# A change to a kernel

A Trainium2 kernel in raw Bass. Each change is traced through the code before it is run; then its result is given, and at the end why.

## The inputs

From the reference program:

~~~python
kernel_name = 'mk_cond_seq_d1_seqx_r2_a3c5b6'
~~~

The reference program's inputs, by name, type and shape:

~~~text
x: float32 [2, 2048, 576]
cond_1152: float32 [2, 576]
L0_cond_w_mod: float32 [576, 3456]
L0_cond_b_mod: float32 [3456]
L0_cond_w_qkv: float32 [576, 1728]
L0_cond_b_qkv: float32 [1728]
L0_cond_g_q: float32 [36]
L0_cond_g_k: float32 [36]
L0_cond_w_proj: float32 [576, 576]
L0_cond_b_proj: float32 [576]
L0_cond_w1: float32 [576, 2304]
L0_cond_b1: float32 [2304]
L0_cond_w2: float32 [2304, 576]
L0_cond_b2: float32 [576]
~~~

## The kernel

This version passes the check below. Parts that the changes do not touch are left out, as marked.

~~~python
import concourse.bass as bass
import numpy as np
from concourse import mybir
from contextlib import ExitStack
F32 = mybir.dt.float32
F32R = mybir.dt.float32r
F16 = mybir.dt.float16
BF16 = mybir.dt.bfloat16
I32 = mybir.dt.int32
ALU = mybir.AluOpType
ACT = mybir.ActivationFunctionType
AX = mybir.AxisListType
B, N, H = 2, 2048, 576
NH = 16
HD = H // NH
MLP = 4 * H
EPS = 1e-6
P = 128
KF = H // P
KT = H - KF * P
KC = KF + 1
CH = 512
TPC = CH // P
NCH = N // CH
NT = N // P
GH = 4
NG = NH // GH
GW = GH * HD
QK = 2 * GH
VW = 2 * HD + 1
VP = VW + 1
RW = HD + 1
RP = RW + 1
SW = 3 * HD + 1
SP = 112
FT = MLP // P
HALF = H // 2
WS = 64.0
STEPS = NT // 2
UNITS = GH * NCH
# ... lines 41 to 46 stand in the diff
    shape[axis] = n
    return v.broadcast_to(shape)
class Cut:
    def __init__(self, w, bias, out, cols, thirds=False):
        self.w, self.bias, self.out, self.cols, self.thirds = w, bias, out, cols, thirds
    def part(self, p0, p1, slot, c0):
        row = self.out[p0:p1, slot, :]
# ... lines 54 to 58 left out
class Cutter:
    PIECE = KC * H
    STAGE = PIECE + 2 * H
    def __init__(self, nc, ctx, tag, stage, mats, w2=None, w2s=None):
        sem = lambda n: ctx.enter_context(nc.semaphore(tag + n))
        self.nc, self.mats, self.w2, self.w2s = nc, mats, w2, w2s
# ... lines 65 to 70 left out
        self.count = len(self.pieces) + len(self.lots)
# ... lines 72 to 85 left out
    def load(self, sp, n):
        s = n % self.bufs
        if n >= self.bufs:
            sp.wait_ge(self.low, n - self.bufs + 1)
        if n >= len(self.pieces):
            a, m, words, _, _ = self.lot(n)
            sp.dma_start(words.rearrange("p (f n) -> p f n", n=H),
                         self.w2[a * P:(a + m) * P, :].rearrange("(f p) n -> p f n", p=P)).then_inc(self.landed[s], 16)
            return
        m, c0 = self.pieces[n]
        sp.dma_start(self.staged(s)[:, 0:KF, :], m.w[0:KF * P, c0:c0 + H].rearrange("(k p) n -> p k n", p=P)).then_inc(self.landed[s], 16)
        for half in range(2):
            sp.dma_start(self.staged(s)[half * KT:(half + 1) * KT, KF, :], m.w[KF * P:H, c0:c0 + H]).then_inc(self.landed[s], 16)
        if m.bias is not None:
            for row in (64, 96):
                sp.dma_start(self.biases[row:row + 1, s, :], m.bias[c0:c0 + H].unsqueeze(0)).then_inc(self.landed[s], 16)
    def wait_landed(self, eng, n):
        eng.wait_ge(self.landed[n % self.bufs], 16 * sum(self.loads(q) for q in range(n % self.bufs, n + 1, self.bufs)))
    def cut_high(self, act, n):
        self.wait_landed(act, n)
        if n >= len(self.pieces):
            _, _, words, high, _ = self.lot(n)
            act.activation(high, words, ACT.Copy, scale=WS).then_inc(self.high, 1)
            return
        (m, c0), s = self.pieces[n], n % self.bufs
        x = self.staged(s)
        for k in range(KF):
            act.activation(m.part(0, P, k, c0), m.grouped(x[:, k, :]), ACT.Copy, scale=WS)
        act.activation(m.part(0, KT, 8, c0), m.grouped(x[0:KT, KF, :]), ACT.Copy, scale=WS)
        if m.bias is not None:
            act.wait_ge(self.blank, 1)
            act.activation(m.part(0, KT, 9, c0), m.grouped(x[0:KT, KF, :]), ACT.Copy, scale=WS)
            act.activation(m.part(64, 65, 9, c0), m.grouped(self.biases[64:65, s, :]), ACT.Copy, scale=WS)
            act.activation(self.bias_hi[96:97, s, :], self.biases[96:97, s, :], ACT.Copy, scale=WS)
        act.activation(self.tails[KT:P, s, :], x[KT:P, KF, :], ACT.Copy, scale=WS).then_inc(self.high, 1)
# ... lines 121 to 124 left out
    def cut_low(self, dve, n):
        def lower(out, src, hi):
            return self.nc.vector.scalar_tensor_tensor(out=out, in0=src, scalar=WS, in1=hi, op0=ALU.mult, op1=ALU.subtract)
        self.wait_landed(dve, n)
        dve.wait_ge(self.high, n + 1)
        if n >= len(self.pieces):
            _, _, words, high, low = self.lot(n)
            lower(low, words, high).then_inc(self.low, 1)
            return
        (m, c0), s = self.pieces[n], n % self.bufs
        x = self.staged(s)
        for k in range(KF):
            lower(m.part(0, P, KF + k, c0), m.grouped(x[:, k, :]), m.part(0, P, k, c0))
        last = lower(m.part(KT, P, 8, c0), m.grouped(x[KT:P, KF, :]), m.grouped(self.tails[KT:P, s, :]))
        if m.bias is not None:
            last = lower(m.part(96, 97, 9, c0), m.grouped(self.biases[96:97, s, :]), m.grouped(self.bias_hi[96:97, s, :]))
        last.then_inc(self.low, 1)
def modulation(nc, keep, c, w_mod, b_mod, g_q, g_k, b2, gates_dram, w_qkv):
    with ExitStack() as ctx:
        sb = lambda n, s, d: ctx.enter_context(nc.sbuf_tensor(n, s, d))
        sem = lambda n: ctx.enter_context(nc.semaphore(n))
# ... lines 146 to 150 left out
        rows = sb("rows", [B, 4, KC * P], F32)
# ... lines 152 to 159 left out
        cutter = Cutter(nc, ctx, "q_", sb("stage", [P, 3, Cutter.STAGE], F32), [w_qkv])
# ... lines 161 to 164 left out
        ident_zero, gates_ready, gates_stored = sem("ident_zero"), sem("gates_ready"), sem("gates_stored")
# ... lines 166 to 183 left out
        def _(act):
# ... lines 185 to 187 left out
            act.dma_start(gain2[:, 1, :], bcast(g_k, 0, P)).then_inc(small_loaded, 16)
            act.wait_ge(zeroed, 1)
            act.wait_ge(c_loaded, 16 * 2 * B)
            act.activation(eT[:, :, :], cT[:, :, :], ACT.Exp, scale=-1.0).then_inc(exp_ready, 1)
            for n in range(cutter.count):
                cutter.cut_high(act, n)
        @block.gpsimd
# ... lines 195 to 215 stand in the diff
            dve.wait_ge(exp_ready, 1)
            nc.vector.tensor_scalar_add(rT[:, :, :], eT[:, :, :], 1.0).then_inc(silu_step, 1)
            dve.wait_ge(silu_step, 1)
            nc.vector.reciprocal(eT[:, :, :], rT[:, :, :]).then_inc(silu_step, 1)
            dve.wait_ge(silu_step, 2)
            nc.vector.tensor_tensor(sT[:, :, :], cT[:, :, :], eT[:, :, :], ALU.mult).then_inc(silu_ready, 1)
# ... lines 222 to 273 left out
def split_products(xhi, xlo, w, tokens, cols, bias=True):
    for k in range(KF):
        yield xhi[:, k, tokens], w[:, k, cols]
        yield xhi[:, k, tokens], w[:, KF + k, cols]
        yield xlo[:, k, tokens], w[:, k, cols]
    yield xhi[:, KF, tokens], w[:, 8, cols]
    if bias:
# ... lines 281 to 287 stand in the diff
        xf = x.rearrange("b n h -> (b n) h")
        mv = sb("mv", [P, TPC, 2], F32)
# ... lines 290 to 292 left out
        total = sb("total", [P, TPC * QK], F32)
# ... lines 294 to 300 left out
        txc = sb("txc", [P, QK, HD], F32)
        ttotal = sb("ttotal", [P, QK], F32)
# ... lines 303 to 311 stand in the diff
            size = lambda tensors: sum(-(-int(np.prod(shape[1:])) * (2 if d == F16 else 4) // 32) * 32 for _, shape, d in tensors)
            pad = max(map(size, sets)) - size(sets[-1])
# ... lines 314 to 329 left out
        sq = raw[:, :, 0:2 * GW]
        ps = ctx.enter_context(nc.psum_tensor("at_ps", [P, 8, 512], F32))
# ... lines 332 to 338 stand in the diff
        xt_ready, aff_ready, xhi_ready, xlo_ready = sem("xt"), sem("aff"), sem("xhi"), sem("xlo")
        qkv_ready, raw_ready = sem("qkv"), sem("raw")
        v_ready, total_ready, xc_ready, sq_ready, ssq_ready, msq_ready, hrstd_ready = (
            sem("v"), sem("total"), sem("xc"), sem("sq"), sem("ssq"), sem("msq"), sem("hrstd"))
# ... lines 343 to 349 stand in the diff
        g_scores, g_max, g_diag, g_row, g_done = sem("g_scores"), sem("g_max"), sem("g_diag"), sem("g_row"), sem("g_done")
        block = ctx.enter_context(nc.Block())
        @block.sync
        def _(sp):
            with sp.Fori(0, B) as b:
                with sp.Fori(0, NCH) as j:
                    J = b * NCH + j
                    sp.wait_ge(y_ready, J + 1)
                    sp.wait_ge(x_loaded, 16 * J + 16)
# ... lines 359 to 368 stand in the diff
                v = v32[:, bass.ds(part * NT, NT), h, :]
                gate = lambda n: pool.tensor_tensor(pgate[:, n:n + 1], keep.eps[:, 0:1], keep.eps[:, 0:1], ALU.add)
                pool.wait_ge(pv_done, done * STEPS + 1)
# ... lines 372 to 374 left out
                pool.wait_ge(vh_ready, it * GH + h + 1)
                gate(1)
                pool.tensor_tensor(v16[:, h % 2, :, RW:VW], v, v16[:, h % 2, :, 0:HD], ALU.subtract).then_inc(head_ready, 1)
            with pool.Fori(0, B) as b:
# ... lines 379 to 384 left out
                for j in range(NCH):
                    C = b * NCH + j
# ... lines 387 to 393 left out
                with pool.Fori(0, NG - 1) as g:
                    it = b * NG + g
                    for h in range(GH):
                        for qc in range(NCH):
                            X = (b * (NG - 1) + g) * NT + h * NCH + qc
# ... lines 399 to 410 left out
        def _(act):
# ... lines 412 to 418 left out
            def tile_high(X):
                act.wait_ge(t_yg, X)
                act.wait_ge(t_tq, X)
                act.copy(tstk[:, :, 1:1 + HD], txc[:, :, :]).then_inc(t_high, 1)
            def tile_high_again():
                act.copy(tstk[:, 0:GH, 1 + 2 * HD:SW], txc[:, 0:GH, :])
                act.copy(tstk[:, GH:QK, 1 + HD:1 + 2 * HD], txc[:, GH:QK, :]).then_inc(t_high, 1)
            def tile_store(X, part, tile):
                act.wait_ge(t_tq, X + 1)
                act.copy(qkT[0:SW, bass.ds(part * QK, QK), bass.ds(tile * P, P)],
# ... lines 429 to 436 stand in the diff
                    if s == LAG and not first:
                        keep_oT(unit)
                    act.wait_ge(scores_ready, n + 1)
                    act.wait_ge(pv_done, n + 1 - NP + 1 if not first or s >= NP else unit * STEPS + 1)
# ... lines 441 to 444 left out
                    X, part = cut
# ... lines 446 to 460 left out
            with act.Fori(0, B) as b:
# ... lines 462 to 500 left out
                def group(g, part, cut):
                    it = b * NG + g
                    X = (b * (NG - 1) + g) * NT
# ... lines 504 to 516 left out
        def _(dve):
            def low_parts(unit, u, first=False, cut=None):
                for s in range(STEPS):
                    n, X = unit * STEPS + s, cut
                    if cut is not None and s == 3:
                        dve.wait_ge(t_raw, X + 1)
                        nc.vector.tensor_reduce(ttotal[:, :], traw[:, :, :], AX.X, ALU.add).then_inc(t_total, 1)
                    if cut is not None and s == 7:
                        dve.wait_ge(t_rstd, X + 1)
                        nc.vector.scalar_tensor_tensor(out=txc[:, :, :], in0=txc[:, :, :], scalar=HD ** 0.5, in1=bcast(tssq[:, 1, :], 2, HD),
                                                       op0=ALU.mult, op1=ALU.mult).then_inc(t_yn, 1)
# ... lines 528 to 535 stand in the diff
                        tile_low(X)
                    if s == 3:
                        dve.wait_ge(t_total, X + 1)
                        dve.wait_ge(t_high, 2 * X + 1)
                        nc.vector.scalar_tensor_tensor(out=txc[:, :, :], in0=bcast(ttotal[:, :], 2, HD), scalar=-1.0 / HD, in1=traw[:, :, :],
                                                       op0=ALU.mult, op1=ALU.add).then_inc(t_xc, 1)
                    if s == 5:
                        dve.wait_ge(t_sq, X + 1)
                        nc.vector.tensor_reduce(tssq[:, 0, :], traw[:, :, :], AX.X, ALU.add).then_inc(t_ssq, 1)
                    if s == 7:
                        dve.wait_ge(t_yn, X + 1)
                        nc.vector.tensor_tensor(txc[:, 0:GH, :], txc[:, 0:GH, :], bcast(keep.gain[:, :], 1, GH), ALU.mult).then_inc(t_yg, 1)
            def tile_low(X):
                dve.wait_ge(t_high, 2 * X)
# ... lines 550 to 570 stand in the diff
            with dve.Fori(0, B) as b:
                xt = lambda j, i: xin[:, bass.ds((j % 2) * TPC + i, 1), :].rearrange("p a n -> p (a n)")
                def stats_of(J, j):
                    dve.wait_ge(x_loaded, 16 * (J + 2))
# ... lines 575 to 592 left out
                def low_x(J, j):
                    for k in range(KC):
                        rows = P if k < KF else KT
# ... lines 596 to 614 left out
                for j in range(NCH + 1):
# ... lines 616 to 631 left out
                    if j >= 1:
# ... lines 633 to 640 left out
                        part = stk[:, a, :, :, :]
# ... lines 642 to 648 left out
                def group(g, part, cut):
                    it = b * NG + g
                    X = (b * (NG - 1) + g) * NT
                    with dve.If(dve_unsafe > 0):
                        with dve.Fori(0, GH * NT) as n:
# ... lines 654 to 660 left out
                            nc.vector.tensor_copy(qkT[0:1, bass.ds(part * QK + h, 1), bass.ds(i * P, P)].rearrange("p a n -> p (a n)"),
                                                  ps[0:1, 4, 0:P]).then_inc(g_done, 1)
                        dve.nop()
                    low_parts(it * UNITS, 0, True, X if cut else None)
                    with dve.Fori(1, UNITS) as u:
# ... lines 666 to 672 stand in the diff
        @block.tensor
        def _(pe):
            def scores(unit, part, h, qc, s):
                pe.wait_ge(exp_done, unit * STEPS + s + 1)
# ... lines 677 to 682 left out
            def sums(unit, h, s):
                pe.wait_ge(plo_ready, unit * STEPS + s + 1)
                for a in range(2):
# ... lines 686 to 689 left out
                    last = nc.tensor.matmul(acc[0:RW, bass.ds((unit % 2) * CH, CH)],
                                            vr[:, h % 2, 2 * s + a, 0:RW],
# ... lines 692 to 704 stand in the diff
                    pe.wait_ge(t_evac, X + 1)
                for n in some:
# ... lines 707 to 717 left out
            def transposes(b, j):
                for i in range(TPC):
                    C = b * NCH + j
                    if i == 0:
# ... lines 722 to 728 stand in the diff
                    for e in range(QK):
                        last = nc.tensor.transpose(tq_bank(i)[0:SW, e * P:(e + 1) * P], stk[:, j % 2, i, e, 0:SW], keep.ident16[:, :])
                    last.then_inc(tq_ready, 1)
            pe_unsafe = pe.value_load(keep.unsafe[0:1, 0:1], min_val=0, max_val=1)
# ... lines 733 to 738 stand in the diff
                            last = nc.tensor.transpose(ps[:, 4 + k % 2, i * P:(i + 1) * P], y[:, i, k * P:(k + 1) * P], keep.ident[:, :])
                        last.then_inc(xt_ready, 1)
                def products(j, tiles):
                    C = b * NCH + j
# ... lines 743 to 767 left out
                def group(g, part, cut):
                    it = b * NG + g
# ... lines 770 to 775 left out
                    with pe.If(pe_unsafe > 0):
# ... lines 777 to 782 stand in the diff
                                                        qkT[0:RW, bass.ds(part * QK + GH + h, 1), c * CH:(c + 1) * CH].rearrange("p a n -> p (a n)"),
# ... lines 784 to 786 left out
                            nc.tensor.matmul(ps[0:1, 4, 0:P], keep.ones16[:, 0:1], diag[:, :], start=True, stop=True).then_inc(g_row, 1)
                        pe.wait_ge(g_done, (it + 1) * GH * NT)
                        pe.nop()
                    def attend(h, qc, first=False):
                        u = h * NCH + qc
                        unit, X = it * UNITS + u, X0 + u
                        if first:
                            keys_ready()
                        for s in range(STEPS):
# ... lines 796 to 807 stand in the diff
                                pe.wait_ge(t_raw, X + 1)
# ... lines 809 to 813 left out
                    for s in range(STEPS - LAG, STEPS):
                        sums((it + 1) * UNITS - 1, GH - 1, s)
# ... lines 816 to 835 stand in the diff
        aff = sb("aff", [P, 2, CH], F32)
        ohi = sb("ohi", [P, KC, CH], F16)
        olo = sb("olo", [P, KC, CH], F16)
# ... lines 839 to 844 left out
        w1 = sb("w1", [P, 9, MLP], F16)
        w2s = sb("w2s", [P, 2, FT, H], F16)
        b1col = sb("b1col", [P, FT], F32)
        cutter = Cutter(nc, ctx, "m_", hid[:, :, :, :].rearrange("p a f n -> p a (f n)").bitcast(F32),
                        [Cut(w_proj, b_proj, wp, H), Cut(w1_in, None, w1, MLP)], w2, w2s)
        ps = ctx.enter_context(nc.psum_tensor("ml_ps", [P, 8, 512], F32))
# ... lines 851 to 879 stand in the diff
                             xf[bass.ds(J * CH, CH), :].rearrange("(i p) n -> p i n", p=P)).then_inc(x_loaded, 16)
            def store(J):
# ... lines 882 to 896 stand in the diff
                             x1[:, ((CHUNKS - 1) % 2) * TPC + i, :]).then_inc(stored, 16)
            sp.wait_ge(stored, 16 * (CHUNKS + TPC))
        @block.gpsimd
        def _(pool):
            pool.wait_ge(gates_loaded, 16)
            with pool.Fori(0, CHUNKS) as J:
# ... lines 903 to 907 left out
                for i in range(TPC):
                    row = x1[:, bass.ds((J % 2) * TPC + i, 1), :].rearrange("p a n -> p (a n)")
                    last = pool.tensor_tensor(row, row, gates[:, bass.ds(J // NCH, 1), 2, :].rearrange("p a n -> p (a n)"), ALU.add)
# ... lines 911 to 920 stand in the diff
                    act.wait_ge(xt_ready, n + 1)
# ... lines 922 to 924 left out
                    act.activation(aff[:, k % 2, :], tr_bank(k), ACT.Identity, bias=col(2), scale=col(3)).then_inc(aff_ready, 1)
                    act.wait_ge(aff_ready, n + 1)
                    act.copy(xhi[:, k, :], aff[:, k % 2, :]).then_inc(xhi_ready, 1)
            def gelus(J, f0, f1):
                for f in range(f0, f1):
                    m = J * FT + f
                    act.wait_ge(up_ready, m + 1)
# ... lines 932 to 957 stand in the diff
                gate = gates[:, bass.ds(J // NCH, 1), v, :].rearrange("p a (h n) -> p (a h) n", h=2)
                nc.vector.tensor_tensor(part[:, i % 2, :].rearrange("p (h n) -> p h n", h=2), pair(i), gate, ALU.mult).then_inc(pair_taken, 1)
                dve.wait_ge(pair_taken, r + 1)
                nc.vector.tensor_tensor(row, row, part[:, i % 2, :], ALU.add).then_inc(after, 1)
            def project(J, r0):
                dve.wait_ge(x_loaded, 16 * (J + 1))
# ... lines 964 to 967 left out
                row = lambda i: x1[:, bass.ds((J % 2) * TPC + i, 1), :].rearrange("p a n -> p (a n)")
# ... lines 969 to 983 left out
            def low_x(J, ks=range(KC)):
                for k in ks:
                    rows = P if k < KF else KT
                    dve.wait_ge(xhi_ready, J * KC + k + 1)
                    nc.vector.tensor_tensor(xlo[0:rows, k, :], aff[0:rows, k % 2, :], xhi[0:rows, k, :], ALU.subtract).then_inc(xlo_ready, 1)
            def hidden(J, f0, f1):
                for f in range(f0, f1):
                    m = J * FT + f
                    dve.wait_ge(gelu_done, m + 3)
                    nc.vector.tensor_copy(hhi[:, f, :], g32[:, f % 2, :]).then_inc(hhi_ready, 1)
                    dve.wait_ge(hhi_ready, m + 1)
                    nc.vector.tensor_tensor(hlo[:, f, :], g32[:, f % 2, :], hhi[:, f, :], ALU.subtract).then_inc(hlo_ready, 1)
# ... lines 996 to 1001 left out
            nc.vector.memset(olo[64:P, KF, :], 1.0)
# ... lines 1003 to 1010 stand in the diff
            for n in range(BEFORE_X1, BEFORE_XN):
                cutter.cut_low(dve, n)
            low_x(0)
            for n in range(BEFORE_XN, cutter.count):
                cutter.cut_low(dve, n)
# ... lines 1016 to 1024 stand in the diff
            down(CHUNKS - 1, TPC + 2 * TPC * (CHUNKS - 1))
        @block.tensor
        def _(pe):
            def transposes(src, J, k, ready):
# ... lines 1029 to 1050 stand in the diff
                    pe.wait_ge(pair_taken, r - 1)
                ops = list(ops)
# ... lines 1053 to 1061 left out
            def up(J, f0, f1):
                if f0 == 0:
                    pe.wait_ge(xlo_ready, KC * (J + 1) + 1)
                for f in range(f0, f1):
                    m = J * FT + f
                    piece = ((f + 1) * P - 1) // H
                    if piece > (f * P - 1) // H:
                        pe.wait_ge(cutter.low, piece + 2)
                    pe.wait_ge(gelu_done, m + 1)
                    ops = list(split_products(xhi, xlo, w1, slice(0, CH), slice(f * P, (f + 1) * P), bias=False))
                    for n, (xs, w) in enumerate(ops):
                        last = nc.tensor.matmul(up_bank(f), w, xs, start=(n == 0), stop=(n == len(ops) - 1))
                    last.then_inc(up_ready, 1)
            def down(J, r0, turn=False):
                pe.wait_ge(cutter.low, cutter.count)
                pe.wait_ge(hlo_ready, FT * (J + 1) + 2)
                for i in range(TPC):
                    t = slice(i * P, (i + 1) * P)
                    by_token(i, r0 + i, False, ((l, w) for f in range(FT) for l, w in (
# ... lines 1081 to 1094 stand in the diff
            down(CHUNKS - 1, TPC + 2 * TPC * (CHUNKS - 1))
class Keep:
    def __init__(self, ctx, nc):
# ... lines 1098 to 1104 stand in the diff
        self.gate = sb("gate", [P, 24], F32)
        self.ones16 = sb("ones16", [P, 1], F16)
        self.gain = sb("gain", [P, HD], F32)
# ... lines 1108 to 1120 stand in the diff
    import numpy as _np
    import concourse.bacc as _bacc
# ... lines 1123 to 1130 left out
    o_dram = nc.dram_tensor("attention_out", (B, N, H), F32, kind="Internal").ap()
    gates_dram = nc.dram_tensor("gates_row", (B * 3 * H,), F32, kind="Internal").ap()
    dit_block(nc, *args, out, o_dram, gates_dram)
    return _run(nc, [arrays], core_ids=[0]).results[0]["out_0"]
~~~

## The check

Each version is built for the chip and then run in the instruction-level simulator with its race detector on. The run must end, and the outputs must be finite and agree with the reference within bounds. A version can fail by a data race, a semaphore race, a deadlock, NaN or inf, wrong values, a read of memory that it has not written, or a refusal by the build. The simulator fills memory that was never written with NaN and refuses most reads of bytes that still belong to an earlier tile. The race detector takes semaphore waits and drains, with what follows from them, as order. Queue order serves between TensorE's matmuls and transposes, except in the row-tile case below; on another engine it does not order a compute instruction's write after an earlier compute instruction's read, whatever the distance. It also counts as data races, when nothing orders them, two engines on one PSUM bank and 32-partition quadrant, reads included; two matmuls from different row tiles of one tiling mode into one bank and quadrant; and two Pool instructions in which different Q7 cores both read or both write the same 16 partitions, the cores being counted from each operand's start partition. A wait on an engine's compute instruction covers its earlier compute instructions. Most reads of SBUF or PSUM bytes last written under another tensor's name are refused, padding included.

## Change 1, to the kernel above

~~~diff
--- before.py
+++ after.py
@@ -41,6 +41,8 @@
 LAG = 3
 NP = 4
 SAFE = 64.0
+OT = 2
+OS = 3 * 16
 def bcast(ap, axis, n):
     v = ap.unsqueeze(axis)
     shape = list(v.shape)
@@ -195,21 +197,15 @@
         def _(pool):
             pool.memset(keep.ident[:, :], 0.0).then_inc(ident_zero, 1)
             pool.memset(keep.ident16[:, :], 0.0).then_inc(ident_zero, 1)
-            pool.memset(keep.fold[:, :], 0.0).then_inc(ident_zero, 1)
             pool.memset(keep.power[:, :], -0.5)
             pool.memset(keep.eps[:, :], EPS)
             pool.memset(keep.head_eps[:, :], HD * EPS * WS * WS)
             pool.memset(keep.ones16[:, :], 1.0)
-            pool.wait_ge(ident_zero, 3)
+            pool.wait_ge(ident_zero, 2)
             for m in (keep.ident, keep.ident16):
                 last = pool.affine_select(out=m[:, :], in_=m[:, :], compare_op=ALU.not_equal, fill=1.0,
                                           base=0, pattern=[[-1, P]], channel_multiplier=1)
             last.then_inc(ident_done, 1)
-            pool.affine_select(out=keep.fold[:, :], in_=keep.fold[:, :], compare_op=ALU.not_equal, fill=1.0,
-                               base=0, pattern=[[-1, RP]], channel_multiplier=1).then_inc(ident_zero, 1)
-            pool.wait_ge(ident_zero, 4)
-            pool.affine_select(out=keep.fold[:, 0:HD], in_=keep.fold[:, 0:HD], compare_op=ALU.not_equal, fill=1.0,
-                               base=-RW, pattern=[[-1, HD]], channel_multiplier=1)
         @block.vector
         def _(dve):
             nc.vector.memset(cT[KT:P, KF, :], 0.0).then_inc(zeroed, 1)
@@ -281,7 +277,7 @@
         yield xlo[0:97, KF, tokens], w[0:97, 9, cols]
     else:
         yield xlo[0:KT, KF, tokens], w[0:KT, 8, cols]
-def attention(nc, keep, x, o_dram, wq):
+def attention(nc, keep, x, sums_dram, den_dram, wq):
     with ExitStack() as ctx:
         sb = lambda n, s, d: ctx.enter_context(nc.sbuf_tensor("at_" + n, s, d))
         sem = lambda n: ctx.enter_context(nc.semaphore("at_" + n))
@@ -303,9 +299,7 @@
         diag = txc[:, :, :].rearrange("p e d -> p (e d)").bitcast(F16)[:, 0:P]
         tssq = sb("tssq", [P, 2, QK], F32)
         tstk = sb("tstk", [P, QK, SP], F16)
-        oT = sb("oT", [VW, CH], F32)
-        rden = sb("rden", [P, TPC], F32)
-        og = sb("og", [P, NT, HD], F32)
+        oT = sb("oT", [VW, 2, CH], F32)
         pgate = keep.gate[:, 15:19]
         nmax = mv[:, 0, :]
         def overlaid(*sets):
@@ -332,7 +326,6 @@
         mm_bank = lambda i: ps[:, i, :]
         tq_bank = lambda i: ps[:, 4 + i, :].bitcast(F16)
         acc = ps[:, 4:6, :].rearrange("p a n -> p (a n)")
-        fold_bank = ps[:, 6, :]
         tile_bank = ps[:, 7, :]
         x_loaded = sem("x_loaded")
         stats_ready, mv_ready, var_ready, rstd_ready, y_ready = sem("stats"), sem("mv"), sem("var"), sem("rstd"), sem("y")
@@ -343,7 +336,7 @@
         yn_ready, yg_ready, high_ready, low_ready = sem("yn"), sem("yg"), sem("high"), sem("low")
         tq_ready, tq_act, tq_dve, fixed = sem("tq"), sem("tq_act"), sem("tq_dve"), sem("fixed")
         scores_ready, exp_done, plo_ready, pv_done = sem("scores"), sem("exp"), sem("plo"), sem("pv")
-        oT_ready, fold_ready, rden_ready, o_ready, o_stored = sem("oT"), sem("foldr"), sem("rden"), sem("o"), sem("o_stored")
+        oT_ready, oT_stored = sem("oT"), sem("oT_stored")
         t_mm, t_raw, t_total, t_xc, t_sq, t_ssq, t_msq, t_rstd, t_yn, t_yg, t_high, t_low, t_tq, t_evac = (
             sem("t_" + n) for n in ("mm", "raw", "total", "xc", "sq", "ssq", "msq", "rstd", "yn", "yg", "high", "low", "tq", "evac"))
         vh_ready, head_ready = sem("vh"), sem("head")
@@ -359,10 +352,15 @@
                     sp.dma_start(xin[:, bass.ds((j % 2) * TPC, TPC), :],
                                  xf[bass.ds(b * N + j * CH, CH), :].rearrange("(i p) n -> p i n", p=P)).then_inc(x_loaded, 16)
                 with sp.Fori(0, NH) as h:
-                    sp.wait_ge(o_ready, (b * NH + h + 1) * NCH + 1)
-                    sp.dma_start(o_dram[bass.ds(b * N, N), bass.ds(h * HD, HD)].rearrange("(t p) n -> p t n", p=P),
-                                 og[:, :, :]).then_inc(o_stored, 16)
-            sp.wait_ge(o_stored, 16 * (B * NH + 1))
+                    for qc in range(NCH):
+                        C = b * NCH + qc
+                        sp.wait_ge(oT_ready, (b * NH + h) * NCH + qc + 1 + OT)
+                        for part, row in ((0, 0), (1, RW)):
+                            sp.dma_start(sums_dram[part, bass.ds(C, 1), bass.ds(h * HD, HD), :].rearrange("c d t -> (c d) t"),
+                                         oT[row:row + HD, qc % 2, :]).then_inc(oT_stored, 16)
+                        sp.dma_start(den_dram[bass.ds(C, 1), bass.ds(h, 1), :].rearrange("c h t -> (c h) t"),
+                                     oT[HD:RW, qc % 2, :]).then_inc(oT_stored, 16)
+            sp.wait_ge(oT_stored, OS * (B * NG * UNITS + OT))
         @block.gpsimd
         def _(pool):
             def head(it, part, h, done):
@@ -429,8 +427,9 @@
                          tile_bank.bitcast(F16)[0:SW, :].rearrange("p (e n) -> p e n", e=QK)).then_inc(t_evac, 1)
             def keep_oT(done):
                 act.wait_ge(pv_done, done * STEPS + 1)
-                act.wait_ge(fold_ready, done)
-                act.copy(oT[:, :], acc[0:VW, bass.ds(((done + 1) % 2) * CH, CH)]).then_inc(oT_ready, 1)
+                act.wait_ge(oT_stored, done * OS)
+                slot = (done + 1) % 2
+                act.copy(oT[:, bass.ds(slot, 1), :].rearrange("p a n -> p (a n)"), acc[0:VW, bass.ds(slot * CH, CH)]).then_inc(oT_ready, 1)
             def exps(unit, u, first=False, cut=None):
                 for s in range(STEPS):
                     n = unit * STEPS + s
@@ -528,8 +527,6 @@
                     dve.wait_ge(exp_done, n + 3)
                     high = p[:, s % NP, :].bitcast(BF16).rearrange("p (n t) -> p n t", t=2)[:, :, 1]
                     nc.vector.tensor_tensor(plo[:, s % NP, :], p[:, s % NP, :], high, ALU.subtract).then_inc(plo_ready, 1)
-                    if s == LAG + 3 and not first:
-                        finish(unit, u - 1)
                     if cut is None:
                         continue
                     if s == 1 and not first:
@@ -550,21 +547,13 @@
                 for e, at in ((0, 1 + HD), (GH, 1 + 2 * HD)):
                     last = nc.vector.tensor_tensor(tstk[:, e:e + GH, at:at + HD], txc[:, e:e + GH, :], tstk[:, e:e + GH, 1:1 + HD], ALU.subtract)
                 last.then_inc(t_low, 1)
-            def finish(done, u):
-                dve.wait_ge(fold_ready, done + 1)
-                out = fold_bank[:, 0:TPC * RP].rearrange("p (i d) -> p i d", i=TPC)
-                nc.vector.reciprocal(rden[:, :], out[:, :, HD]).then_inc(rden_ready, 1)
-                dve.wait_ge(rden_ready, done)
-                dve.wait_ge(o_stored, 16 * ((done - 1) // NCH + 1))
-                nc.vector.tensor_tensor(og[:, bass.ds((u % NCH) * TPC, TPC), :], out[:, :, 0:HD],
-                                        bcast(rden[:, :], 2, HD), ALU.mult).then_inc(o_ready, 1)
             nc.vector.memset(xlo[64:P, KF, :], 1.0)
             nc.vector.memset(v16[:, :, :, HD:HD + 1], 1.0)
             nc.vector.memset(tstk[:, 0:GH, 0:1], 0.0)
             nc.vector.memset(tstk[:, GH:QK, 0:1], 1.0)
             nc.vector.memset(vr[:, :, :, HD:HD + 1].bitcast(F32), 1.0)
             for n, (s_, credit) in enumerate(((y_ready, 2), (x_loaded, 16), (xlo_ready, 1), (aff_ready, 1), (ssq_ready, 1), (exp_done, 2), (pv_done, 1),
-                               (o_ready, 1), (fold_ready, 1), (o_stored, 16), (g_max, 1),
+                               (oT_ready, OT), (oT_stored, OS * OT), (g_max, 1),
                                                (t_ssq, 1), (t_high, 1), (t_tq, 1), (t_evac, 2))):
                 nc.vector.memset(keep.gate[:, n:n + 1], 0.0).then_inc(s_, credit)
             dve_unsafe = dve.value_load(keep.unsafe[0:1, 0:1], min_val=0, max_val=1)
@@ -666,7 +655,6 @@
                         low_parts(it * UNITS + u, u, False, X + u if cut else None)
                     if cut:
                         tile_low(X + NT)
-                    finish((it + 1) * UNITS, UNITS - 1)
                 with dve.Fori(0, NG - 1) as g:
                     group(g, g % 2, True)
                 group(NG - 1, (NG - 1) % 2, False)
@@ -692,13 +680,6 @@
                                             plo[:, s % NP, a * CH:(a + 1) * CH],
                                             start=False, stop=(s == STEPS - 1 and a == 1), skip_group_check=True)
                 last.then_inc(pv_done, 1)
-            def fold(done):
-                pe.wait_ge(oT_ready, done)
-                pe.wait_ge(o_ready, done)
-                for i in range(TPC):
-                    last = nc.tensor.matmul(fold_bank[:, i * RP:(i + 1) * RP], oT[0:VW, i * P:(i + 1) * P], keep.fold[0:VW, :],
-                                            start=True, stop=True)
-                last.then_inc(fold_ready, 1)
             def tile_products(X, u, g, some):
                 ops = list(split_products(xhi, xlo, wq, bass.ds(u * P, P), slice(None)))
                 if some.start == 0:
@@ -722,7 +703,7 @@
                         pe.wait_ge(low_ready, C + 1)
                         pe.wait_ge(high_ready, 2 * C + 2)
                     if j == 0 and i == 0:
-                        pe.wait_ge(o_ready, b * NG * UNITS + 1)
+                        pe.wait_ge(oT_ready, b * NG * UNITS + OT)
                     elif j > 0 and i == 0:
                         pe.wait_ge(tq_act, 2 * C)
                         pe.wait_ge(tq_dve, 2 * C)
@@ -733,6 +714,7 @@
             with pe.Fori(0, B) as b:
                 def turn(J):
                     pe.wait_ge(y_ready, J + 3)
+                    pe.wait_ge(oT_ready, b * NG * UNITS + OT)
                     for k in range(KC):
                         pe.wait_ge(aff_ready, J * KC + k + (0 if k else 1))
                         for i in range(TPC):
@@ -777,6 +759,7 @@
                         with pe.Fori(0, GH * NT) as n:
                             G, h, i = it * GH * NT + n, n // NT, n % NT
                             keys_ready()
+                            pe.wait_ge(oT_ready, it * UNITS + OT)
                             pe.wait_ge(g_max, G + 1)
                             for c in range(NCH):
                                 last = nc.tensor.matmul(ps[:, c, :], qkT[0:RW, bass.ds(part * QK + h, 1), bass.ds(i * P, P)].rearrange("p a n -> p (a n)"),
@@ -796,12 +779,12 @@
                             scores(unit, part, h, qc, s)
                             if s == LAG and isinstance(qc, int):
                                 pe.wait_ge(head_ready, it * GH + h + 1)
+                            if s == LAG:
+                                pe.wait_ge(oT_ready, unit - 1 + OT)
                             if s >= LAG:
                                 sums(unit, h, s - LAG)
                             elif not first:
                                 sums(unit - 1, h - 1 if isinstance(qc, int) else h, s - LAG + STEPS)
-                            if s == LAG + 2 and not first:
-                                fold(unit)
                             if cut and s < 2:
                                 tile_products(X, u, g, range(7 * s, 7 * s + 7))
                             if cut and s == 4 and not first:
@@ -816,20 +799,32 @@
                     if cut:
                         pe.wait_ge(t_raw, X0 + NT)
                         tile_transposes(X0 + NT)
-                    fold((it + 1) * UNITS)
                 with pe.Fori(0, NG - 1) as g:
                     group(g, g % 2, True)
                 group(NG - 1, (NG - 1) % 2, False)
-def mlp(nc, keep, x, o_dram, out, w_proj, b_proj, w1_in, b1, w2, gates_dram):
+def head_rows(k):
+    f, end = k * P, min((k + 1) * P, H)
+    while f < end:
+        h, d = f // HD, f % HD
+        heads = (end - f) // HD if d == 0 else 0
+        width = heads * HD if heads else min(HD - d, end - f)
+        yield f - k * P, f - k * P + width, h, max(heads, 1)
+        f += width
+def mlp(nc, keep, x, sums_dram, den_dram, rden_dram, out, w_proj, b_proj, w1_in, b1, w2, gates_dram):
     with ExitStack() as ctx:
         sb = lambda n, s, d: ctx.enter_context(nc.sbuf_tensor("ml_" + n, s, d))
         sem = lambda n: ctx.enter_context(nc.semaphore("ml_" + n))
         xf = x.rearrange("b n h -> (b n) h")
         outf = out.rearrange("b n h -> (b n) h")
         gates = sb("gates", [P, B, 3, H], F32)
-        tok = sb("tok", [P, TPC, KC * P], F32)
+        held = sb("held", [P, 2 * 3 * CH], F32)
+        tok = held[:, 0:TPC * KC * P].rearrange("p (i n) -> p i n", i=TPC)
+        slot = held[:, :].rearrange("p (s v n) -> p s v n", s=2, v=3)
+        total = lambda k: slot[:, k % 2, 0, :]
         x1 = sb("x1", [P, 2 * TPC, H], F32)
         part = sb("part", [P, 2, H], F32)
+        DW = NH * N // P
+        den_half = lambda t, b: t[b * NCH:(b + 1) * NCH, :, :].rearrange("c h t -> (c h t)").rearrange("(p n) -> p n", p=P)
         stats = sb("stats", [P, TPC, 2, 6], F32)
         mv = sb("mv", [P, TPC, 2], F32)
         rstd = sb("rstd", [P, 2, TPC], F32)
@@ -851,29 +846,39 @@
         up_bank = lambda f: ps[:, f % 2, :]
         pair = lambda r: ps[:, 2 + 2 * (r % 2):4 + 2 * (r % 2), 0:HALF]
         tr_bank = lambda k: ps[:, 6 + k % 2, :]
-        o_loaded, x_loaded, stored = sem("o_loaded"), sem("x_loaded"), sem("stored")
-        ot_ready, ohi_ready, olo_ready = sem("ot"), sem("ohi"), sem("olo")
+        held_loaded, x_loaded, stored = [sem("held_loaded0"), sem("held_loaded1")], sem("x_loaded"), sem("stored")
+        den_loaded, rden_ready, rden_stored = sem("den_loaded"), sem("rden"), sem("rden_stored")
+        added, o_ready, ohi_ready, olo_ready = sem("added"), sem("o"), sem("ohi"), sem("olo")
         pair_ready, pair_taken, x1_ready = sem("pair"), sem("pair_taken"), sem("x1r")
         stats_ready, mv_ready, var_ready, rstd_ready, y_ready, x1b_ready = (
             sem("stats"), sem("mv"), sem("var"), sem("rstd"), sem("y"), sem("x1b"))
         xt_ready, aff_ready, xhi_ready, xlo_ready = sem("xt"), sem("aff"), sem("xhi"), sem("xlo")
         up_ready, gelu_done, hhi_ready, hlo_ready, out_ready = sem("up"), sem("gelu"), sem("hhi"), sem("hlo"), sem("outr")
         CHUNKS = B * NCH
-        WITH_UP = ((0, FT // 2, (0, 1)), (FT // 2, FT // 2 + 2, (2, 3)), (FT // 2 + 2, FT // 2 + 4, (4,)), (FT // 2 + 4, FT, ()))
+        ADD_AT, HIGH_AT, LOW_AT = ({f0 + 3 * k: k for k in range(KC)} for f0 in (1, 2, 3))
+        sides = lambda k: (0,) if k < KF else (0, KT)
+        loads = [len(sides(k)) * (2 + len(list(head_rows(k)))) for k in range(KC)]
+        per_chunk = [sum(loads[a::2]) for a in range(2)]
+        so_far = [sum(loads[k % 2:k + 1:2]) for k in range(KC)]
         WITH_DOWN = ((0, 1), (2, 3), (4,), ())
         BEFORE_X1, BEFORE_XN = 3, 5
         gates_loaded, b1_loaded = sem("gates_loaded"), sem("b1_loaded")
         block = ctx.enter_context(nc.Block())
         @block.sync
         def _(sp):
-            def load(J, first=False, weights=False):
-                if not first:
-                    sp.wait_ge(xt_ready, J * KC)
-                o = o_dram[bass.ds(J * CH, CH), :].rearrange("(i p) n -> p i n", p=P)
-                sp.dma_start(tok[:, :, 0:H], o).then_inc(o_loaded, 16)
-                sp.dma_start(tok[:, :, H:KC * P], o[:, :, KF * P:H]).then_inc(o_loaded, 16)
-                if weights:
-                    cutter.load(sp, 0)
+            def load_sums(J, ks):
+                for k in ks:
+                    rows = P if k < KF else KT
+                    if k >= 2:
+                        sp.wait_ge(olo_ready, J * KC + k - 1)
+                    for side in sides(k):
+                        for part in range(2):
+                            sp.dma_start(slot[side:side + rows, k % 2, part, :],
+                                         sums_dram[part, bass.ds(J, 1), k * P:k * P + rows, :].rearrange("c d t -> (c d) t")).then_inc(held_loaded[k % 2], 16)
+                        for p0, p1, h, heads in head_rows(k):
+                            den = rden_dram[bass.ds(J, 1), h:h + heads, :].rearrange("c h t -> (c h) t")
+                            sp.dma_start(slot[side + p0:side + p1, k % 2, 2, :], bcast(den, 1, (p1 - p0) // heads)).then_inc(held_loaded[k % 2], 16)
+            def load_x(J, first=False):
                 if not first:
                     sp.wait_ge(stored, 16 * J)
                 sp.dma_start(x1[:, bass.ds((J % 2) * TPC, TPC), :],
@@ -882,15 +887,34 @@
                 sp.wait_ge(out_ready, TPC * (J + 1))
                 sp.dma_start(outf[bass.ds(J * CH, CH), :].rearrange("(i p) n -> p i n", p=P),
                              x1[:, bass.ds((J % 2) * TPC, TPC), :]).then_inc(stored, 16)
-            load(0, first=True, weights=True)
+            for b in range(B):
+                sp.dma_start(part[:, b, 0:DW], den_half(den_dram, b)).then_inc(den_loaded, 16)
+            cutter.load(sp, 0)
+            load_x(0, first=True)
+            for b in range(B):
+                sp.wait_ge(rden_ready, b + 1)
+                sp.dma_start(den_half(rden_dram, b), part[:, b, DW:2 * DW]).then_inc(rden_stored, 16)
+            sp.wait_ge(rden_stored, 16 * B)
+            load_sums(0, (0, 1))
             sp.dma_start(gates[:, :, :, :].rearrange("p b v n -> p (b v n)"), bcast(gates_dram, 0, P)).then_inc(gates_loaded, 16)
             with nc.allow_non_contiguous_dma(reason="a short vector"):
                 sp.dma_start(b1col[:, :], b1.rearrange("(f p) -> p f", p=P)).then_inc(b1_loaded, 16)
-            for n in range(1, cutter.count):
+            for n in range(1, BEFORE_X1):
                 cutter.load(sp, n)
-            with sp.Fori(0, CHUNKS - 1) as J:
-                load(J + 1)
+            load_sums(0, (2, 3, 4))
+            for n in range(BEFORE_X1, cutter.count):
+                cutter.load(sp, n)
+            sp.wait_ge(xt_ready, KC)
+            load_sums(1, (0, 1))
+            with sp.Fori(0, CHUNKS - 2) as J:
+                load_x(J + 1)
+                load_sums(J + 1, (2, 3, 4))
+                sp.wait_ge(xt_ready, (J + 2) * KC)
+                load_sums(J + 2, (0, 1))
                 store(J)
+            load_x(CHUNKS - 1)
+            load_sums(CHUNKS - 1, (2, 3, 4))
+            store(CHUNKS - 2)
             for i in range(TPC):
                 sp.wait_ge(out_ready, TPC * (CHUNKS - 1) + i + 1)
                 sp.dma_start(outf[(CHUNKS - 1) * CH + i * P:(CHUNKS - 1) * CH + (i + 1) * P, :],
@@ -911,10 +935,9 @@
                 last.then_inc(x1b_ready, 1)
         @block.scalar
         def _(act):
-            def high_o(J, ks=range(KC)):
-                for k in ks:
-                    act.wait_ge(ot_ready, J * KC + k + 1)
-                    act.copy(ohi[:, k, :], tr_bank(k)).then_inc(ohi_ready, 1)
+            def high_o(J, k):
+                act.wait_ge(o_ready, J * KC + k + 1)
+                act.copy(ohi[:, k, :], total(k)).then_inc(ohi_ready, 1)
             def affine(J):
                 for k in range(KC):
                     n = J * KC + k
@@ -932,26 +955,33 @@
                     act.wait_ge(hlo_ready, m + 1)
                     act.activation(g32[:, f % 2, :], up_bank(f), ACT.Gelu_apprx_tanh, bias=b1col[:, f:f + 1],
                                    scale=1.0 / WS).then_inc(gelu_done, 1)
-            high_o(0)
-            for n in range(BEFORE_XN):
+            cutter.cut_high(act, 0)
+            for k in range(KC):
+                high_o(0, k)
+            for n in range(1, BEFORE_XN):
                 cutter.cut_high(act, n)
             affine(0)
             for n in range(BEFORE_XN, cutter.count):
                 cutter.cut_high(act, n)
             act.wait_ge(b1_loaded, 16)
             with act.Fori(0, CHUNKS - 1) as J:
-                for f0, f1, ks in WITH_UP:
-                    gelus(J, f0, f1)
-                    high_o(J + 1, ks)
+                for f in range(FT):
+                    gelus(J, f, f + 1)
+                    if f in HIGH_AT:
+                        high_o(J + 1, HIGH_AT[f])
                 affine(J + 1)
             gelus(CHUNKS - 1, 0, FT)
         @block.vector
         def _(dve):
-            def low_o(J, ks=range(KC)):
-                for k in ks:
-                    rows = P if k < KF else KT
-                    dve.wait_ge(ohi_ready, J * KC + k + 1)
-                    nc.vector.tensor_tensor(olo[0:rows, k, :], tr_bank(k)[0:rows, :], ohi[0:rows, k, :], ALU.subtract).then_inc(olo_ready, 1)
+            def whole_o(J, k):
+                dve.wait_ge(held_loaded[k % 2], 16 * (per_chunk[k % 2] * J + so_far[k]))
+                nc.vector.tensor_tensor(total(k), total(k), slot[:, k % 2, 1, :], ALU.add).then_inc(added, 1)
+                dve.wait_ge(added, J * KC + k + 1)
+                nc.vector.tensor_tensor(total(k), total(k), slot[:, k % 2, 2, :], ALU.mult).then_inc(o_ready, 1)
+            def low_o(J, k):
+                rows = P if k < KF else KT
+                dve.wait_ge(ohi_ready, J * KC + k + 1)
+                nc.vector.tensor_tensor(olo[0:rows, k, :], total(k)[0:rows, :], ohi[0:rows, k, :], ALU.subtract).then_inc(olo_ready, 1)
             def residual(J, i, r, v, after):
                 row = x1[:, bass.ds((J % 2) * TPC + i, 1), :].rearrange("p a n -> p (a n)")
                 dve.wait_ge(pair_ready, r + 1)
@@ -1003,8 +1033,14 @@
             for n, (s_, credit) in enumerate(((stored, 16), (gelu_done, 2), (hlo_ready, 2), (xlo_ready, 1))):
                 nc.vector.memset(keep.gate[:, n:n + 1], 0.0).then_inc(s_, credit)
             cutter.clear()
-            low_o(0)
-            for n in range(BEFORE_X1):
+            for b in range(B):
+                dve.wait_ge(den_loaded, 16 * B)
+                nc.vector.reciprocal(part[:, b, DW:2 * DW], part[:, b, 0:DW]).then_inc(rden_ready, 1)
+            cutter.cut_low(dve, 0)
+            for k in range(KC):
+                whole_o(0, k)
+                low_o(0, k)
+            for n in range(1, BEFORE_X1):
                 cutter.cut_low(dve, n)
             dve.wait_ge(gates_loaded, 16)
             project(0, 0)
@@ -1016,9 +1052,12 @@
             dve.wait_ge(cutter.low, cutter.count)
             nc.vector.memset(keep.gate[:, 22:23], 0.0)
             with dve.Fori(0, CHUNKS - 1) as J:
-                for f0, f1, ks in WITH_UP:
-                    hidden(J, f0, f1)
-                    low_o(J + 1, ks)
+                for f in range(FT):
+                    hidden(J, f, f + 1)
+                    if f in ADD_AT:
+                        whole_o(J + 1, ADD_AT[f])
+                    if f in LOW_AT:
+                        low_o(J + 1, LOW_AT[f])
                 project(J + 1, TPC + 2 * TPC * J)
                 down(J, 2 * TPC + 2 * TPC * J, turn=True)
             hidden(CHUNKS - 1, 0, FT)
@@ -1029,22 +1068,13 @@
                 for i in range(TPC):
                     last = nc.tensor.transpose(tr_bank(k)[:, i * P:(i + 1) * P], src[:, i, k * P:(k + 1) * P], keep.ident[:, :])
                 last.then_inc(ready, 1)
-            def turn_o(J, ks=range(KC), first=False):
-                if ks:
-                    pe.wait_ge(o_loaded, 32 * (J + 1))
-                for k in ks:
-                    if k >= 2:
-                        pe.wait_ge(olo_ready, J * KC + k - 1)
-                    elif not first:
-                        pe.wait_ge(aff_ready, J * KC)
-                    transposes(tok, J, k, ot_ready)
-            def turn_y(J, ks=range(KC)):
+            def turn_y(J, ks=range(KC), first=False):
                 pe.wait_ge(y_ready, J + 1)
                 for k in ks:
                     if k >= 2:
                         pe.wait_ge(aff_ready, J * KC + k - 1)
-                    else:
-                        pe.wait_ge(olo_ready, (J + 1) * KC)
+                    elif not first:
+                        pe.wait_ge(aff_ready, J * KC)
                     transposes(tok, J, k, xt_ready)
             def by_token(i, r, first, ops):
                 if not first or i >= 2:
@@ -1081,14 +1111,11 @@
                         (hhi[:, f, t], w2s[:, 0, f, :]), (hhi[:, f, t], w2s[:, 1, f, :]), (hlo[:, f, t], w2s[:, 0, f, :]))))
                     if turn and WITH_DOWN[i]:
                         turn_y(J + 1, WITH_DOWN[i])
-            turn_o(0, first=True)
             pe.wait_ge(cutter.low, 1)
             project(0, 0, first=True)
-            turn_y(0)
+            turn_y(0, first=True)
             with pe.Fori(0, CHUNKS - 1) as J:
-                for f0, f1, ks in WITH_UP:
-                    up(J, f0, f1)
-                    turn_o(J + 1, ks)
+                up(J, 0, FT)
                 project(J + 1, TPC + 2 * TPC * J)
                 down(J, 2 * TPC + 2 * TPC * J, turn=True)
             up(CHUNKS - 1, 0, FT)
@@ -1098,7 +1125,6 @@
         sb = lambda n, s, d: ctx.enter_context(nc.sbuf_tensor(n, s, d))
         self.ident = sb("ident", [P, P], F32)
         self.ident16 = sb("ident16", [P, P], F16)
-        self.fold = sb("fold", [P, RP], F32)
         self.power = sb("power", [P, TPC * QK], F32)
         self.eps = sb("eps", [P, TPC], F32)
         self.head_eps = sb("head_eps", [P, TPC * QK], F32)
@@ -1108,13 +1134,15 @@
         self.unsafe = sb("unsafe", [P, 1], I32)
         self.cols = sb("cols", [P, B, 4, KC], F32)
 def dit_block(nc, x, c, w_mod, b_mod, w_qkv, b_qkv, g_q, g_k, w_proj, b_proj, w1, b1, w2, b2, out, o_dram, gates_dram):
-    o_flat = o_dram.rearrange("b n h -> (b n) h")
+    sums_dram = nc.dram_tensor("head_sums", (2, B * NCH, H, CH), F32, kind="Internal").ap()
+    den_dram = nc.dram_tensor("head_den", (B * NCH, NH, CH), F32, kind="Internal").ap()
+    rden_dram = nc.dram_tensor("head_rden", (B * NCH, NH, CH), F32, kind="Internal").ap()
     with ExitStack() as ctx:
         keep = Keep(ctx, nc)
         with nc.sbuf_tensor("wq", [P, 10, 3 * H], F16) as wq:
             modulation(nc, keep, c, w_mod, b_mod, g_q, g_k, b2, gates_dram, Cut(w_qkv, b_qkv, wq, 3 * H, thirds=True))
-            attention(nc, keep, x, o_flat, wq)
-        mlp(nc, keep, x, o_flat, out, w_proj, b_proj, w1, b1, w2, gates_dram)
+            attention(nc, keep, x, sums_dram, den_dram, wq)
+        mlp(nc, keep, x, sums_dram, den_dram, rden_dram, out, w_proj, b_proj, w1, b1, w2, gates_dram)
 _INS = ["x", "cond_1152"] + ["L0_cond_" + n for n in
         ("w_mod", "b_mod", "w_qkv", "b_qkv", "g_q", "g_k", "w_proj", "b_proj", "w1", "b1", "w2", "b2")]
 def kernel(**inputs):
~~~

### Trace

1. The diff, in order.
- Constants `OT = 2` and `OS = 3 * 16`.
- Modulation: `keep.fold` is gone; the `ident_zero` wait falls from 3 to 2.
- Attention arguments: `sums_dram`, `den_dram` replace `o_dram`.
- `oT` becomes `[VW, 2, CH]`; `rden`, `og` and `fold_bank` go.
- Semaphores: `oT_ready`, `oT_stored` replace five.
- SP issues three stores per unit into DRAM.
- ACT `keep_oT` has two slots.
- DVE loses `finish`; the credits change.
- PE loses `fold`; five waits move to `oT_ready`.
- MLP: `held` carries `tok` and `slot`; new SP loads, reciprocals, `whole_o`, `high_o`, `low_o`; `turn_o` goes.
- `dit_block`: three DRAM tensors.

2. Modulation. Two memsets now increment `ident_zero`, and the wait is 2. Every printed use of `keep.fold` is deleted with it. This closes.

3. The accumulator in PSUM. `sums(unit)` writes half `unit % 2` of banks 4 and 5. The new wait at `s == LAG` is `pe.wait_ge(oT_ready, unit - 1 + OT)`. For unit 2 that is 3: the credit of 2 plus one copy, which is unit 0, the previous holder of half 0. For unit 5 it is 6, so copies 0 to 3 are done, and unit 3 was the holder of half 1. At unit 0 the wait is 1, met by the credit. Does the guarded path reuse bank 4 too early? It waits `it * UNITS + OT`, all earlier units. `turn` and the first `transposes` wait for the same count. The PSUM side closes.

4. `oT` from ACT to SP. `keep_oT(done)` copies unit `done - 1` into slot `(done + 1) % 2`, the parity of `done - 1`. SP stores unit U after `oT_ready >= U + 1 + OT`, from `qc % 2`. NCH is 4, so that parity is U's. Rows 0:36, 37:73 and 36:37 are inside the 73 partitions copied. The DRAM blocks are `[36, 512]` and `[1, 512]`. The data and its read-after-write order hold.

5. The slot's reuse, SP back to ACT. The stores each do `.then_inc(oT_stored, 16)`, three per unit, 48 in all, on one semaphore for both slots. The start credit is `OS * OT` = 96. ACT does `act.wait_ge(oT_stored, done * OS)`. First trips: `keep_oT(1)` waits 48 and `keep_oT(2)` waits 96, both met by credit. `keep_oT(3)` overwrites slot 0 and waits 144, so it needs 48 from the stores, meant to be unit 0's. Can unit 1's stores be in flight then?

6. SP's only wait before unit 1's stores is `oT_ready >= 4`, which `keep_oT(2)` raises. `keep_oT(2)` waited only for the credit, so it says nothing of unit 0's stores. SP has no `wait_ge(oT_stored, ...)` inside the loop; the one at the end is `OS * (B * NG * UNITS + OT)`. So six DMAs, 96 counts, can be outstanding while ACT needs 48 of them. Those 48 may come partly from unit 1's stores, for instance its one-row `den_dram` store, with unit 0's still reading slot 0.

7. Does queue order on SP close that? The Trainium skill's page on DMA says completion is not FIFO per issuing engine: a DMA runs on up to 16 engines that finish independently, and with two DMAs in flight on one semaphore a wait meant for the first can be met by the second's early increments; it asks for one semaphore per in-flight slot. The shapes here, 36 rows and 1 row, even use different numbers of engines. The order is not there.

8. A middle trip: `keep_oT(20)` overwrites slot 1, last used by unit 17. It waits 960, so 864 real, units 0 to 17. Unit 18's stores were issued on `oT_ready >= 21`, raised by `keep_oT(19)`, which waited 912, so 816 real, units 0 to 16 if counted as meant. Units 17 and 18 can both be outstanding. The same holds at later units within a batch. By contrast, the old load of `xin` has `sp.wait_ge(x_loaded, 16 * J + 16)` before each issue, with a credit of 16, so just one load is ever counted at a time. That guard has no counterpart for `oT_stored`.

9. MLP start. `den_loaded` is waited for at 16 * B, the full total, so no mix. The reciprocals write `part[:, b, 256:512]`, inside H = 576. `rden_stored` is again waited for in full before `load_sums`, so the DRAM read follows the write. Attention's tail waits for all `oT_stored`, so `den_dram` and `sums_dram` are complete by then.

10. `held_loaded` has one semaphore per slot parity. Loads for k = 2 wait `olo_ready >= J * KC + 1`, after `low_o` of k = 0, hence after `whole_o` consumed slot 0. For k = 4 the wait is `J * KC + 3`. Slots k = 0, 1 of the next chunk wait for `xt_ready` at the full KC of the chunk before, covering PE's reads of `tok`. For k = 4 both halves of the partitions are loaded by `sides(4)` = (0, 64). Sound.

11. Deadlock in the MLP. SP places `load_sums(0, (2, 3, 4))` after pieces 1 and 2; DVE runs `cut_low(0)` and then `whole_o(0, 0)`, needing only piece 0 and k = 0. In the loop, `load_x(J + 1)` waits `16 * (J + 1)`: credit 16 plus J stores, all issued in earlier trips. `load_sums(J + 2, (0, 1))` waits for transposes that PE does in `down(J)`, which need nothing later from SP. FT is 18 and the last `LOW_AT` key is 3 + 12 = 15, so all five k fit. No cycle appears.

12. Operands. The broadcast of `den` gives a `[heads, width, CH]` source against a `[rows, CH]` destination; counts match, and whether the builder takes the differing ranks is not shown. `total`, `slot` are SBUF, aligned in partitions. That is a lesser risk.

13. Weighing. The only fault with a complete argument is `oT_stored`: from `keep_oT(3)` on, the wait can be met by increments of two different units' stores, and nothing orders these. It lies in attention, before the MLP. It would be reported as a semaphore race; the overwrite of `oT` under a running store is its consequence. The forecast is a failure by a semaphore race.

Verdict before the run: it fails with a semaphore race (chance of passing: 13 in 100).

### Result

The version failed with a semaphore race.

~~~text
SemaphoreRace: Activation (I-9062) waits for semaphore $160 at_oT_stored >= 144, which can be met by SP (I-402) (incremented it to 112), SP (I-407) (incremented it to 128), SP (I-416) (incremented it to 144) and also by SP (I-428) (incremented it to 160), SP (I-433) (incremented it to 176), SP (I-440) (incremented it to 192): on hardware the wait may pass after either.
~~~

## Trying a fix

Steps 5 to 8 found this. `at_oT_stored >= 144` is `keep_oT(3)`: the 96 credit plus unit 0's stores I-402, I-407 and I-416; I-428, I-433 and I-440 are unit 1's. SP must hold each unit's stores until all earlier ones have landed; `done` is a register value, so ACT cannot pick a semaphore by slot with a plain Python index.

~~~diff
--- before.py
+++ after.py
@@ -356,4 +356,5 @@
                         C = b * NCH + qc
                         sp.wait_ge(oT_ready, (b * NH + h) * NCH + qc + 1 + OT)
+                        sp.wait_ge(oT_stored, ((b * NH + h) * NCH + qc + OT) * OS)
                         for part, row in ((0, 0), (1, RW)):
                             sp.dma_start(sums_dram[part, bass.ds(C, 1), bass.ds(h * HD, HD), :].rearrange("c d t -> (c d) t"),
~~~

Before unit U's stores SP now waits for 48 * (U + 2), the credit and every earlier store. Unit 1's increments therefore follow the 144 that `keep_oT(3)` counts, and each later trip repeats this. Both slots stay in use and no wait needs a later store, so no deadlock arises. The main risk is a second fault in the MLP, whose semaphores read as sound but whose code is partly left out. Chance of passing: 83 in 100.

The patched version passed the check.

The run confirms that the added SP wait removes the race, with no second fault behind it; the version was not run on a chip. It cures the fault and gives up the overlap of two units' stores. "SP must hold" overstates: a separate semaphore for each slot would also keep the counts apart. That `done` is a register value in every call rests on left-out ACT lines.

## Why change 1 failed

The rule is from the Trainium skill's page on DMA: two DMAs in flight on one semaphore can fill each other's count. Before the change, `finish` waited on `o_stored` for the previous head's store before it raised the `o_ready` that releases the next, so stores were counted one at a time. A chip is open to harm: the copy may overwrite a slot still being stored. No chip run is shown.

The trace in hindsight. The forecast was right. Steps 5 to 7 decided it: the wait for 144, SP's issue of unit 1 on `oT_ready >= 4`, and the rule that completion is not FIFO per issuing engine. Step 8's numbers recount correctly: 20 * 48 = 960, less 96 is 864, which is 18 units; 19 * 48 = 912, less 96 is 816, which is 17 units. Step 1 miscounts: the diff adds four `oT_ready` waits on PE, not five, and only the one in `transposes` replaces an `o_ready` wait; the verdict does not rest on it. Step 12 left open whether the builder takes the broadcast `den` source; the failing run got past the build, and the patched version passed with that load untouched, so the doubt is settled. Step 13's overwrite of `oT` as a consequence is not reported by the message.

To carry over. When a double-buffered slot is freed by a DMA completion count shared by both slots, check that the next stores are issued only after a wait for the earlier stores' full count, on the issuer or on an engine whose signal releases it, or give each slot its own semaphore; queue order on the issuing engine does not supply that order.
